# A change to a kernel

A Trainium2 kernel in raw Bass for eight cores. Each change is traced through the code before it is run; then its result is given, and at the end why.

## The inputs

The reference program's inputs, by name, type and shape, before any split over the cores:

~~~text
L0_attn_hidden_states: float32 [8, 1024, 128]
L0_attn_norm_w: float32 [128]
L0_attn_norm_b: float32 [128]
L0_attn_in_proj_w: float32 [512, 128]
L0_attn_conv_w: float32 [256, 1, 4]
L0_attn_conv_b: float32 [256]
L0_attn_x_proj_w: float32 [96, 256]
L0_attn_dt_proj_w: float32 [256, 64]
L0_attn_dt_proj_b: float32 [256]
L0_attn_A_log: float32 [256, 16]
L0_attn_D: float32 [256]
L0_attn_out_proj_w: float32 [128, 256]
L0_ffn_mix_kernel: float32 [3, 128]
L0_ffn_W1: float32 [9, 128, 32]
L0_ffn_b1: float32 [9, 32]
L0_ffn_W2: float32 [9, 32, 128]
L0_ffn_b2: float32 [9, 128]
L0_ffn_Wo1: float32 [128, 32]
L0_ffn_bo1: float32 [32]
L0_ffn_Wo2: float32 [32, 9]
L0_ffn_bo2: float32 [9]
L0_ffn_gamma: float32 [128]
L0_ffn_beta: float32 [128]
~~~

## The kernel

This version passes the check below. Parts that the changes do not touch are left out, as marked.

~~~python
import numpy as np
import concourse.bass as bass
from concourse import mybir
from contextlib import ExitStack
f32 = mybir.dt.float32
bf16 = mybir.dt.bfloat16
ALU = mybir.AluOpType
ACT = mybir.ActivationFunctionType
AX = mybir.AxisListType
CORES, SEQ, DM = 8, 1024, 128
DI, DS, DC, DR = 256, 16, 4, 64
PATHS, PW = 9, 32
P = 128
TILES = SEQ // P
BLK = DI // P
DW = 32
NP = P // DW
# ... lines 18 to 24 stand in the diff
W = BLK * NG
UNITS = NC * W
DVE_N = (0, 1)
ST_RING = 3
# ... lines 29 to 83 stand in the diff
    return s < NG or s % NG in DVE_N
def dve_made(s):
    return sum(on_dve(i) for i in range(s + 1))
# ... lines 87 to 90 left out
class Steps:
    def __init__(self, eng, sem):
        self.eng, self.sem, self.count = eng, sem, 0
    def did(self, ins):
        ins.then_inc(self.sem, 1)
        self.count += 1
    def wait(self):
        self.eng.wait_ge(self.sem, self.count)
def build(nc, x_in, head_in, convw_in, mid_in, tail_in, out):
# ... lines 100 to 104 left out
    with ExitStack() as ctx:
        def sb(name, shape, dt=f32):
            return ctx.enter_context(nc.sbuf_tensor(name, shape, dt))
        def ps(name, shape, dt=f32):
            return ctx.enter_context(nc.psum_tensor(name, shape, dt))
        def sem(name):
            return ctx.enter_context(nc.semaphore(name))
# ... lines 112 to 118 left out
        ident, wx, convb, normw, normb, a_neg, dpar, mix, b1, wo2, bo2, desc, wz = (part(head, HEAD, n) for n in HEAD)
        xpw, dtw, bsel, ssum = (part(mid, MID, n) for n in MID)
        wo, w1, w2, gamma, beta, pathsel32 = (part(tail, TAIL, n) for n in TAIL)
        xpw = xpw.rearrange("p (k n) -> p k n", k=BLK)
        bsel = bsel.rearrange("p (g n) -> p g n", g=2)
        wo = wo.rearrange("p (k m) -> p k m", k=BLK)
        w2 = w2.rearrange("p (k m) -> p k m", k=3)
# ... lines 126 to 128 left out
        ident2 = sb("ident2", [P, P])
        diag_d = sb("diag_d", [P, BLK, P])
        diag_mix = sb("diag_mix", [P, 3, P])
        selrep = sb("selrep", [P, J, NP, DW])
        pathsel = sb("pathsel", [P, 3, P], bf16)
        ones = sb("ones", [PW + 1, P])
# ... lines 135 to 141 left out
        xt = sb("xt", [P, TILES, DM])
# ... lines 143 to 155 left out
        st = sb("st", [P, ST_RING * NG, J * (1 + TM)])
        yc = sb("yc", [P, YC_RING, J * TM])
        g = zs
# ... lines 159 to 174 stand in the diff
        dec = [ps(f"dec{i}", [P, 1024]) for i in range(2)]
        by_bank = ps("by_bank", [P, 1024])
# ... lines 177 to 179 left out
        x_loaded = [sem(f"x_loaded{i}") for i in range(3)]
# ... lines 181 to 184 left out
        tail_loaded = sem("tail_loaded")
# ... lines 186 to 197 left out
        pathsel_ready = sem("pathsel_ready")
# ... lines 199 to 205 left out
        dt_loaded = [[sem(f"dt_loaded{c}_{k}") for k in range(BLK)] for c in range(NC)]
        du_loaded = [[sem(f"du_loaded{c}_{k}") for k in range(BLK)] for c in range(NC)]
# ... lines 208 to 217 left out
        du_ready = sem("du_ready")
        dt_full = sem("dt_full")
# ... lines 220 to 226 stand in the diff
        pool_prod = sem("pool_prod")
        scan_done = sem("scan_done")
# ... lines 229 to 231 left out
        gate_done = sem("gate_done")
        mv_ready = [sem(f"mv_ready{i}") for i in range(4)]
        rs_ready = [sem(f"rs_ready{i}") for i in range(4)]
        choice_copied = sem("choice_copied")
# ... lines 236 to 243 left out
        def full(name, c):
            b, i = JOB_AT[name, c]
            return bank_full[b], i + 1
        def freed(name, c):
            b, i = JOB_AT[name, c]
            return bank_free[b], i + 1
        def bank_of(name, c):
            return banks[JOB_AT[name, c][0]]
        def free_sem(name, c):
            return bank_free[JOB_AT[name, c][0]]
        def full_sem(name, c):
            return bank_full[JOB_AT[name, c][0]]
# ... lines 256 to 266 left out
        def decays_of(s):
            t = CH[s // W]
            return dec[s % 2][:, 0:J * (1 + t)].rearrange("p (j t) -> p j t", j=J)
# ... lines 270 to 277 stand in the diff
            return bank[:, 0:BLK * t].rearrange("p (k t) -> p k t", k=BLK)
        def first_dt(k):
# ... lines 280 to 283 left out
        def _(sp):
            sp.dma_start(xt[:, 0:2, :], x_tok[:, 0:2, :]).then_inc(x_loaded[0], 16)
            sp.dma_start(convr[:, :], convw_in.unsqueeze(0)).then_inc(convr_loaded, 16)
            sp.dma_start(head[:, 0:HEAD_FIRST], head_in[:, 0:HEAD_FIRST]).then_inc(head_loaded, 16)
            sp.dma_start(xt[:, 2:4, :], x_tok[:, 2:4, :]).then_inc(x_loaded[1], 16)
            sp.dma_start(mid[:, :], mid_in).then_inc(mid_loaded, 16)
            sp.dma_start(head[:, HEAD_FIRST:], head_in[:, HEAD_FIRST:]).then_inc(wz_loaded, 16)
            sp.dma_start(xt[:, 4:, :], x_tok[:, 4:, :]).then_inc(x_loaded[2], 16)
            sp.dma_start(tail[:, :], tail_in).then_inc(tail_loaded, 16)
            def store_bc(c):
                sp.wait_ge(*freed("dbl", c))
# ... lines 295 to 304 left out
            def store_rows(c, k):
                cols = slice(k * CH[c], (k + 1) * CH[c])
# ... lines 307 to 310 left out
            def spread(tile, dram, c, k, loaded):
                cols = slice(k * J * CH[c], (k + 1) * J * CH[c])
# ... lines 313 to 348 left out
        def _(pe):
            mm = nc.tensor.matmul
            def take(name, c):
                b, i = JOB_AT[name, c]
                if i > 0:
                    pe.wait_ge(bank_free[b], i)
                elif b >= 2:
                    pe.wait_ge(scan_done, UNITS)
                return banks[b]
            def transpose_tokens(c):
# ... lines 359 to 363 left out
                last.then_inc(full_sem("transpose", c), 1)
# ... lines 365 to 369 left out
            def project_first_x(k):
                name = ("xa", "xb")[k]
                bank = take(name, 0)
                pe.wait_ge(*freed("transpose", 0))
                pe.wait_ge(wcx_ready, k + 1)
                pe.wait_ge(pads_ready, 1)
# ... lines 376 to 382 stand in the diff
                convolve(c, 1, bank[:, 1, :]).then_inc(full_sem("x", c), 1)
            def project_z(c):
                bank = halves(take("z", c), CH[c])
# ... lines 386 to 390 left out
                last.then_inc(full_sem("z", c), 1)
            def project_dbl(c):
# ... lines 393 to 395 left out
                for job in x_jobs(c):
                    pe.wait_ge(*freed(*job))
# ... lines 398 to 400 left out
                last.then_inc(full_sem("dbl", c), 1)
            def project_first_dt():
                pe.wait_ge(*freed("dbl", 0))
                rows = DR + 2 * DS + 1
# ... lines 405 to 407 left out
            def project_dt(c):
                bank = halves(take("dt", c), CH[c])
                pe.wait_ge(*freed("dbl", c))
                rows = DR + 2 * DS + 1
# ... lines 412 to 423 left out
            def project_b(c):
# ... lines 425 to 427 left out
                else:
                    pe.wait_ge(dve_prod, dve_made(W * c - 1))
# ... lines 430 to 433 left out
            def sum_states(s):
                c, k, n = unit(s)
                y = y_of(c)
                if n == 0:
                    if s == 0:
                        pe.wait_ge(diag_ready, 1)
                    else:
                        pe.wait_ge(gate_done, s // NG)
                    mm(y, diag_d[:, k, :], u[:, k, tok(c)], start=True, stop=False)
                pe.wait_ge(cmul_done, s + 1)
                for j in range(J):
# ... lines 445 to 471 stand in the diff
                pe.wait_ge(*freed("x1t", c))
                if c == FFNS[0]:
# ... lines 474 to 537 stand in the diff
                    last = mm(cols[i], hid8[0:PW + PATHS, i * P:(i + 1) * P], w2[0:PW + PATHS, 2, :],
                              start=False, stop=i == b - a - 1)
                last.then_inc(full_sem("Y", c), 1)
# ... lines 541 to 562 left out
            for q in range(2 * STEPS):
# ... lines 564 to 566 left out
                for c in range(1, NC):
                    if q == before(c, "PROJ_B"):
                        project_b(c)
                for c in range(NC):
# ... lines 571 to 576 stand in the diff
                            choice(c)
                        if q == past(c, "SCORES"):
                            scores(c)
                        if q == past(c, "HB"):
# ... lines 581 to 592 stand in the diff
                for c in range(1, NC):
                    if q == before(c, "PROJ_DBL"):
# ... lines 595 to 598 left out
                for c in range(2, NC):
                    if q == before(c, "PROJ_XB"):
                        project_xb(c)
# ... lines 602 to 608 stand in the diff
        def _(act):
            table = nc.scalar.preload_act_table_set
            activate = nc.scalar.activation
            steps = Steps(act, act_step)
            def copy_transposed(c):
                act.wait_ge(*full("transpose", c))
                a, b = TR_TILES[c]
                activate(ht[:, DC - 1 + P * a:DC - 1 + P * b], bank_of("transpose", c)[:, 0:P * (b - a)], ACT.Identity,
                         scale=normw[:, 0:1], bias=normb[:, 0:1]).then_inc(free_sem("transpose", c), 1)
            def silu_first_x(k):
                name = ("xa", "xb")[k]
                act.wait_ge(*full(name, 0))
                activate(u[:, k, tok(0)], bank_of(name, 0)[:, 0:CH[0]], ACT.Silu, bias=convb[:, k:k + 1]
                         ).then_inc(free_sem(name, 0), 1)
            def silu_x(c):
                act.wait_ge(*full("x", c))
# ... lines 625 to 628 left out
            def norm3(c):
                act.wait_ge(nb_ready, FFNS.index(c) + 1)
                for t in range(*FFN_TILES[c]):
                    last = activate(y_out[:, t, :], s_[:, t, :], ACT.Identity, scale=rs[3][:, 0, t:t + 1],
                                    bias=nb[:, t:t + 1])
# ... lines 634 to 646 left out
                         ).then_inc(free_sem("dbl", c), 1)
# ... lines 648 to 662 left out
            def softplus_first(k):
                act.wait_ge(dt_full, k + 1)
                cols = slice(0, CH[0])
# ... lines 666 to 675 left out
            def decays(s, segs):
# ... lines 677 to 687 left out
                cols = decays_of(s)
# ... lines 689 to 696 left out
            def inverse_root(i, group):
                a, b = group
                v = rs[i][:, 1, a:b]
                act.wait_ge(mv_ready[i], LN_GROUPS[i].index(group) + 1)
                steps.did(activate(v, mv[i][:, a:b, 1], ACT.Ln, bias=eps[:, 0:1]))
                steps.wait()
                activate(rs[i][:, 0, a:b], v, ACT.Exp, scale=-0.5).then_inc(rs_ready[i], 1)
# ... lines 704 to 736 stand in the diff
            def z_window(c):
                return min(w for w in windows if w > before(c, "PROJ_Z"))
            def silus(q):
# ... lines 740 to 748 left out
                if q == windows[0]:
                    act.wait_ge(*full("z", 0))
                    activate(zs[:, :, tok(0)], halves(bank_of("z", 0), CH[0]), ACT.Silu).then_inc(free_sem("z", 0), 1)
# ... lines 752 to 772 left out
            for q in range(2 * STEPS):
# ... lines 774 to 776 left out
                for c in range(NC):
                    if c in FFNS:
                        if q == past(c, "OUT3") and c < NC - 1:
                            norm3(c)
                        if q == past(c, "ROOT3"):
                            inverse_root(3, FFN_TILES[c])
                        if q == past(c, "ROOT2"):
                            inverse_root(2, FFN_TILES[c])
                        if q == past(c, "CHOICE"):
# ... lines 786 to 797 stand in the diff
                    copy_last_hidden(last_group)
                    table("natural_log_exp_and_others")
                silus(q)
                for c in range(NC):
                    if c > 0 and q == before(c, "PROJ_DT"):
                        softplus_parts(c)
                    if c > 0 and q == before(c, "PROJ_DBL"):
# ... lines 805 to 811 stand in the diff
            tt, ts = nc.gpsimd.tensor_tensor, nc.gpsimd.tensor_scalar
            steps = Steps(pool, pool_step)
            def inverse_root(i, group):
                a, b = group
                v = rs[i][:, 1, a:b]
                pool.wait_ge(mv_ready[i], LN_GROUPS[i].index(group) + 1)
                steps.did(ts(v, mv[i][:, a:b, 1], EPS, None, ALU.add))
                steps.wait()
                tt(rs[i][:, 0, a:b], v, neg_half[:, a:b], ALU.pow).then_inc(rs_ready[i], 1)
            def product_with_b(s):
                c, k, n = unit(s)
                first = min(i for i in range(NG) if i not in DVE_N)
# ... lines 824 to 879 left out
            pool.wait_ge(tail_loaded, 16)
            nc.gpsimd.tensor_copy(pathsel[:, :, :], pathsel32.rearrange("p (k n) -> p k n", k=3)
                                  ).then_inc(pathsel_ready, 1)
# ... lines 883 to 885 left out
            for q in range(2 * STEPS):
# ... lines 887 to 889 left out
                if odd and 0 < s <= UNITS:
                    if s % NG == 0 and (s - 1) // W + 1 < NC:
                        save_states(s - 1)
                    if s < UNITS:
                        times_c(s - 1)
# ... lines 895 to 905 stand in the diff
            tt, ts, stt = nc.vector.tensor_tensor, nc.vector.tensor_scalar, nc.vector.scalar_tensor_tensor
            steps = Steps(dve, dve_step)
            def statistics(i, group, src):
                a, b = group
                for t in range(a, b):
                    last = nc.vector.bn_stats(bn[i][:, t, :], src(t))
                steps.did(last)
                steps.wait()
                for t in range(a, b):
                    last = nc.vector.bn_aggr(mv[i][:, t, :], bn[i][:, t, :])
                last.then_inc(mv_ready[i], 1)
            def root_ready(i, group):
                dve.wait_ge(rs_ready[i], LN_GROUPS[i].index(group) + 1)
            def normalise(i, t, dst, src):
                return ts(dst, src, mv[i][:, t, 0:1], rs[i][:, 0, t:t + 1], ALU.subtract, ALU.mult)
            def softplus_small(c):
                cols = slice(0, CH[c])
# ... lines 923 to 928 left out
            def softplus_first(k):
                cols = slice(0, CH[0])
# ... lines 931 to 941 left out
                steps.wait()
                tt(dt, dt, t_, ALU.add).then_inc(dt_ready, 1)
                dve.wait_ge(dt_ready, k + 1)
                tt(du, dt, u[:, k, tok(0)], ALU.mult).then_inc(du_ready, 1)
            def copy_first_dbl():
                dve.wait_ge(*full("dbl", 0))
                nc.vector.tensor_copy(xd[0:DR + 2 * DS, 0, 0:CH[0]], bank_of("dbl", 0)[0:DR + 2 * DS, 0:CH[0]]
                                      ).then_inc(free_sem("dbl", 0), 1)
            def last_times_c(s):
# ... lines 951 to 954 left out
                tt(products_of(s), segments(s)[:, :, 1:], bc_of(c)[:, 1, n, :].unsqueeze(1).broadcast_to([P, J, CH[c]]),
                   ALU.mult).then_inc(cmul_done, 1)
            def negative_means(c):
# ... lines 958 to 976 stand in the diff
                    dve.wait_ge(pads_ready, 1)
                    dve.wait_ge(rep_full, 2)
                    dve.wait_ge(bc_loaded[0], 16 * NP)
                if s < NG:
                    tt(segments(s)[:, :, 1:], first_rep(by_bank),
                       bc_of(0)[:, 0, n, :].unsqueeze(1).broadcast_to([P, J, CH[0]]), ALU.mult).then_inc(dve_prod, 1)
# ... lines 983 to 994 left out
            def scan(s):
# ... lines 996 to 1005 left out
                size = J * (1 + CH[c])
# ... lines 1007 to 1009 left out
            def gate(c, k):
                dve.wait_ge(ysum_done, W * c + NG * (k + 1))
                dve.wait_ge(*freed("z", c))
                if c > 0:
# ... lines 1014 to 1036 stand in the diff
                steps.did(tt(e, v, top.unsqueeze(2).broadcast_to(wide), ALU.is_equal))
                steps.wait()
                steps.did(tt(e, e, desc[:, :].unsqueeze(1).broadcast_to(wide), ALU.mult))
# ... lines 1040 to 1054 stand in the diff
                bank = bank_of("Y", c)
                return lambda t: bank[:, (t - a) * DM:(t - a + 1) * DM]
            def norm2_statistics(c):
                dve.wait_ge(*full("Y", c))
                statistics(2, FFN_TILES[c], second_source(c))
            def norm2(c):
                a, b = FFN_TILES[c]
                src = second_source(c)
                bank = bank_of("Y", c)
                dve.wait_ge(mv_ready[2], FFNS.index(c) + 1)
                for t in range(a, b):
                    last = stt(s_[:, t, :], src(t), mv[2][:, t, 0:1], gamma[:, :], ALU.subtract, ALU.mult)
# ... lines 1067 to 1076 stand in the diff
                statistics(3, FFN_TILES[c], lambda t: s_[:, t, :])
            def norm3(c):
                root_ready(3, FFN_TILES[c])
                for t in range(*FFN_TILES[c]):
                    last = normalise(3, t, y_out[:, t, :], s_[:, t, :])
                last.then_inc(out_ready, 1)
            nc.vector.memset(warm, 0.0).then_inc(warm_ready, 1)
            nc.vector.memset(ones[:, :], 1.0)
# ... lines 1085 to 1090 stand in the diff
            last.then_inc(pads_ready, 1)
            def norm0_statistics(i):
                dve.wait_ge(x_loaded[i], 16)
                statistics(0, LN_GROUPS[0][i], lambda t: xt[:, t, :])
# ... lines 1095 to 1102 left out
            for k in range(BLK):
                cols = slice(k * P, (k + 1) * P)
# ... lines 1105 to 1118 left out
            for q in range(2 * STEPS):
# ... lines 1120 to 1126 left out
                for c in range(NC):
                    if c in FFNS:
# ... lines 1129 to 1135 left out
                        if q == past(c, "STAT2"):
                            norm2_statistics(c)
                        if q == past(c, "DVE_KEEP"):
# ... lines 1139 to 1150 stand in the diff
                        norm1_statistics(c)
                    if q == past(c, "GATE1"):
                        gate(c, 1)
# ... lines 1154 to 1158 left out
def kernel(**inputs):
# ... lines 1160 to 1163 left out
    A = {k.replace("L0_", ""): _np.ascontiguousarray(v) for k, v in inputs.items()}
    F = _np.float32
# ... lines 1166 to 1169 left out
    def padded(rows, start, v):
        full = _np.zeros((rows,) + v.shape[1:], F)
        full[start:start + len(v)] = v
        return full
    w1 = _np.concatenate([A["ffn_W1"].transpose(1, 0, 2).reshape(128, 288), A["ffn_Wo1"]], axis=1)
    b1 = padded(384, 0, _np.concatenate([A["ffn_b1"].reshape(288), A["ffn_bo1"]]))
    w2 = padded(384, 0, _np.concatenate([A["ffn_W2"].reshape(288, 128), A["ffn_b2"]]))
# ... lines 1177 to 1183 left out
    pathsel = _np.zeros((128, 384), F)
# ... lines 1185 to 1205 left out
    args = [nc.dram_tensor(name, a.shape, _mybir.dt.float32, kind="ExternalInput").ap() for name, a in feeds[0].items()]
    args.append(nc.dram_tensor("out_y", (1024, 128), _mybir.dt.float32, kind="ExternalOutput").ap())
# ... lines 1208 to 1210 left out
~~~

## The check

Each version is built for the chip and then run in the instruction-level simulator with its race detector on. The run must end, and the outputs must be finite and agree with the reference within bounds. A version can fail by a data race, a semaphore race, a deadlock, NaN or inf, wrong values, a read of memory that it has not written, or a refusal by the build. The simulator fills memory that was never written with NaN and refuses most reads of bytes that still belong to an earlier tile.

## Change 1, to the kernel above

~~~diff
--- before.py
+++ after.py
@@ -18,7 +18,7 @@
 J = P // DW
 NG = DS // NP
 EPS = 1e-5
-CH = [152, 248, 248, 248, 128]
+CH = [156, 248, 248, 248, 124]
 NC = len(CH)
 TM = max(CH)
 START = [sum(CH[:c]) for c in range(NC + 1)]
@@ -29,55 +29,69 @@
 YC_RING = 4
 SUM_LAG = 2
 AHEAD = 2
-TR_TILES = [(0, 2), (2, 4), (4, 6), (6, 7), (7, 8)]
+TR_TILES = [(0, 2), (2, 4), (4, 6), (6, 8)]
 OUT_TILES = [(0, 1), (1, 3), (3, 5), (5, 7), (7, 8)]
-FFN_TILES = [None, (0, 2), (2, 4), (4, 6), (6, 8)]
+EXTRA = {2: 4, 3: 4}
+FFN_TILES = [None, (0, 2), (2, 5), (5, 7), (7, 8)]
+WIDE = max(b - a for a, b in FFN_TILES[1:])
+X1B_FROM = 2
+X1B_TILE = FFN_TILES[X1B_FROM][0]
 FFNS = [c for c in range(NC) if FFN_TILES[c]]
 HEAD = dict(ident=P, wx=DI, convb=BLK, normw=1, normb=1, alog=BLK * J * NG, dpar=BLK, mix=3, b1=3, wo2=PATHS,
             bo2=PATHS, desc=PATHS, wz=DI)
 HEAD_FIRST = sum(HEAD.values()) - DI
 MID = dict(xpw=BLK * (DR + 2 * DS), dtw=DI, bsel=2 * P, ssum=DW)
 TAIL = dict(wo=BLK * DM, w1=PATHS * PW + PW, w2=3 * DM, gamma=DM, beta=DM, pathsel=3 * P)
-BEFORE = dict(TRANSPOSE=-27, PROJ_XA=-23, PROJ_XB=-21, SILU=-19, PROJ_DBL=-18, PROJ_DT=-17, SOFT=-14, POOL_SOFT=-13,
+BEFORE = dict(TRANSPOSE=-24, PROJ_XA=-21, PROJ_XB=-21, SILU=-19, PROJ_DBL=-18, PROJ_DT=-17, SOFT=-15, POOL_SOFT=-12,
               PROJ_Z=-13, PROJ_B=-7)
-PAST = dict(GATE0=-3, GATE1=2, OUT=3, STAT1=3, ROOT1=4, NORM1=5, X1T=6, MIX=7, HB=11, HA=14, HA_ACT=14, SCORES=14,
-            CHOOSE=15, CHOICE=15, KEEP=17, DVE_KEEP=17, SECOND=20, STAT2=24, ROOT2=23, NORM2=26, ROOT3=33, NORM3=34,
-            OUT3=34)
-NEAR = dict(X1B=9, GATE0=-5, GATE1=1, OUT=2, STAT1=4, ROOT1=5, NORM1=6, X1T=6, MIX=10, HB=11, HA=13, HA_ACT=14,
-            SCORES=12, CHOOSE=13, CHOICE=17, KEEP=19, DVE_KEEP=17, SECOND=21, STAT2=21, ROOT2=23, NORM2=26, ROOT3=28,
-            NORM3=37, OUT3=40)
-LAST = dict(X1B=5, GATE0=-6, GATE1=0, OUT=4, STAT1=3, ROOT1=2, NORM1=4, X1T=6, MIX0=4, MIX=6, TABLE=10, HB=11, HA=13,
-            HA_ACT=13, SCORES=13, CHOOSE=11, CHOICE=17, KEEP=20, DVE_KEEP=21, SECOND=26, STAT2=23, ROOT2=33,
-            NORM2=26, ROOT3=37, NORM3=44, OUT3=24)
+PAST = dict(X1B=10, GATE0=-5, GATE1=2, OUT0=2, OUT=2, STAT1=5, ROOT1=5, NORM1=6, X1T=7, MIX=8, HB=11, HA=14,
+            HA_ACT=14, SCORES=13, CHOOSE=15, CHOICE=15, CHOICE8=15, KEEP=18, DVE_KEEP=18, SECOND0=21, SECOND=23,
+            STAT2=24, ROOT2=24, NORM2=26, ROOT3=34, NORM3=36, OUT3=37)
+NEAR = dict(X1B=7, GATE0=-6, GATE1=2, OUT0=2, OUT=2, STAT1=4, ROOT1=3, NORM1=5, X1T=7, MIX=10, HB=11, HA=12,
+            HA_ACT=14, SCORES=13, CHOOSE=13, CHOICE=15, CHOICE8=15, KEEP=17, DVE_KEEP=17, SECOND0=20, SECOND=22,
+            STAT2=23, ROOT2=23, NORM2=24, ROOT3=31, NORM3=30, OUT3=39)
+LAST = dict(X1B=7, GATE0=-7, GATE1=1, OUT0=3, OUT=5, STAT1=3, ROOT1=0, NORM1=5, X1T=6, TABLE=10, HB=14, HA=19,
+            HA_ACT=21, SCORES=15, CHOOSE=13, CHOICE=21, CHOICE8=28, KEEP=22, DVE_KEEP=16, SECOND0=14, SECOND=31,
+            STAT2=21, ROOT2=32, NORM2=27, ROOT3=33, NORM3=28, OUT3=29)
 LATE = 4
-STEPS = UNITS + 1 + max(LAST.values()) // 2
-LASTBANK = dict(HB=2, HA=3, scores=4, choice=5, MA=2, MB=4, Y=6)
-BANK = dict(transpose=0, x=0, dbl=1, dt=0, z=0, out=1, x1t=1, mix=1, HB=1, HA=0, scores=1, choice=1, MA=1, MB=0, Y=0)
+STEPS = UNITS + 1 + max(*LAST.values(), max(NEAR.values()) - 2 * W) // 2
+LASTBANK = dict(out=5, HB=5, HA0=5, scores=3, choice=6, MA0=2, MB=5, Y=4)
+BANK = dict(transpose=1, x=0, dbl=1, dt=0, z=0, out=1, x1t=1, mix=1, HB=1, HA0=0, HA1=0, scores=1, choice=1, MA0=1,
+            MA1=0, MB=0, Y=0)
+MIXW = 40
 PROLOGUE = [("transpose", 0, 0), ("xa", 0, 0), ("xb", 0, 1), ("dbl", 0, 0), ("transpose", 1, 1), ("x", 1, 0),
             ("z", 0, 1)]
 def before(c, name):
     return 2 * W * c + BEFORE[name] + LATE * (c == 1 and name != "PROJ_B")
 def past(c, name):
     return 2 * W * (c + 1) + (PAST, NEAR, LAST)[max(0, c - NC + 3)][name]
+def parts(c, name):
+    a, b = FFN_TILES[c]
+    return [(name + "0", (0, 1))] if 2 * (b - a) * P <= 512 else [(name + "0", (0,)), (name + "1", (1,))]
 def bank_orders():
     order = [(i - 100, 0, 0, name, c, bank) for i, (name, c, bank) in enumerate(PROLOGUE)]
     done = [(name, c) for name, c, _ in PROLOGUE]
     for c in range(NC):
         jobs = [("dt", "PROJ_DT"), ("dbl", "PROJ_DBL"), ("x", "PROJ_XA"), ("z", "PROJ_Z"), ("transpose", "TRANSPOSE")]
         for i, (name, at) in enumerate(jobs):
+            if name == "transpose" and c >= len(TR_TILES):
+                continue
             if (name, c) not in done and (name, c) not in (("x", 0), ("dt", 0)):
                 order.append((before(c, at), NC + i, c, name, c, BANK[name]))
-        jobs = [("MA", "KEEP"), ("MB", "KEEP"), ("Y", "SECOND"), ("choice", "CHOICE"), ("scores", "SCORES"),
-                ("HB", "HB"), ("HA", "HA"), ("mix", "MIX"), ("x1t", "X1T"), ("out", "OUT")]
+        jobs = [("x1t", "X1T"), ("out", "OUT0")]
+        if c in FFNS:
+            jobs = [(name, "KEEP") for name, _ in parts(c, "MA")] + [("MB", "KEEP"), ("Y", "SECOND0"),
+                    ("choice", "CHOICE"), ("scores", "SCORES"), ("HB", "HB")] + [
+                    (name, "HA") for name, _ in parts(c, "HA")] + [("mix", "MIX")] * (c < NC - 1) + jobs
         for i, (name, at) in enumerate(jobs):
-            if name in ("x1t", "out") or c in FFNS and (name, c) != ("mix", NC - 1):
-                bank = LASTBANK.get(name, BANK[name]) if c == NC - 1 else BANK[name]
-                order.append((past(c, at), c, i, name, c, bank))
+            bank = LASTBANK.get(name, BANK[name]) if c == NC - 1 else BANK[name]
+            order.append((past(c, at), c, i, name, c, bank))
     order.sort()
     return [[(name, c) for _, _, _, name, c, b in order if b == bank] for bank in range(7)]
 BANK_JOBS = bank_orders()
 JOB_AT = {job: (b, i) for b, jobs in enumerate(BANK_JOBS) for i, job in enumerate(jobs)}
-LN_GROUPS = [[(0, 2), (2, 4), (4, 8)], OUT_TILES, [t for t in FFN_TILES if t], [t for t in FFN_TILES if t]]
+OUT_ALL = [(a, b + (c in EXTRA)) for c, (a, b) in enumerate(OUT_TILES)]
+LN_GROUPS = [[(0, 2), (2, 4), (4, 8)], OUT_ALL, [t for t in FFN_TILES if t], [t for t in FFN_TILES if t]]
 def unit(s):
     return s // W, s // NG % BLK, s % NG
 def on_dve(s):
@@ -159,16 +173,18 @@
         warm = zs[:, 0, 0:512]
         x1 = sb("x1", [P, TILES, DM])
         x1t = sb("x1t", [P, SEQ + 2])
-        xm = sb("xm", [P, 2, 2 * P])
-        x1b = sb("x1b", [P, 4, DM])
-        hid = sb("hid", [P, 2, 2 * P])
-        hid8 = sb("hid8", [P, 2 * P])
-        tanh_t = sb("tanh_t", [P, 2 * P])
-        oh_t = sb("oh_t", [P, 2 * P], bf16)
+        xm = sb("xm", [P, 2, WIDE * P])
+        x1e = sb("x1e", [P, DM])
+        x1b = sb("x1b", [P, TILES - X1B_TILE, DM])
+        w1m = sb("w1m", [P, 3, PATHS * PW + PW])
+        hid = sb("hid", [P, 2, WIDE * P])
+        hid8 = sb("hid8", [P, WIDE * P])
+        tanh_t = sb("tanh_t", [P, WIDE * P])
+        oh_t = sb("oh_t", [P, WIDE * P], bf16)
         s_ = xt
         y_out = hn
-        hot = sb("hot", [P, 2, PATHS], bf16)
-        score_max = [sb(f"score_max{i}", [P, 2]) for i in range(2)]
+        hot = sb("hot", [P, WIDE, PATHS], bf16)
+        score_max = [sb(f"score_max{i}", [P, WIDE]) for i in range(2)]
         bn = [sb(f"bn{i}", [P, TILES, 6]) for i in range(4)]
         mv = [sb(f"mv{i}", [P, TILES, 2]) for i in range(4)]
         rs = [sb(f"rs{i}", [P, 2, TILES]) for i in range(4)]
@@ -220,7 +236,7 @@
         tanh_done = sem("tanh_done")
         x1b_ready = sem("x1b_ready")
         ident16_ready = sem("ident16_ready")
-        x1_mixed = sem("x1_mixed")
+        w1m_ready = sem("w1m_ready")
         nb_ready = sem("nb_ready")
         decay_done = sem("decay_done")
         dve_prod = sem("dve_prod")
@@ -270,8 +286,19 @@
         def products_of(s):
             t = CH[s // W]
             return yc[:, s % YC_RING, 0:J * t].rearrange("p (j t) -> p j t", j=J)
+        def width(c):
+            a, b = FFN_TILES[c]
+            return P * (b - a)
         def mixed_of(c):
-            return xm[:, FFNS.index(c) % 2, :]
+            return xm[:, FFNS.index(c) % 2, 0:width(c)]
+        def blocks_of(name, c, ks):
+            return bank_of(name, c)[:, 0:len(ks) * width(c)].rearrange("p (k t) -> p k t", k=len(ks))
+        def out_rows(c):
+            a, b = OUT_TILES[c]
+            rows = [(t, P, x1[:, t, :]) for t in range(a, b)]
+            if c in EXTRA:
+                rows.append((b, EXTRA[c], x1e[0:EXTRA[c], :]))
+            return rows
         def y_of(c):
             return y_bank[:, 0:CH[c]]
         def halves(bank, t):
@@ -376,7 +403,7 @@
                 convolve(0, k, bank[:, 0:CH[0]]).then_inc(full_sem(name, 0), 1)
             def project_xa(c):
                 bank = halves(take("x", c), CH[c])
-                pe.wait_ge(*freed("transpose", c))
+                pe.wait_ge(*freed("transpose", min(c, len(TR_TILES) - 1)))
                 convolve(c, 0, bank[:, 0, :])
             def project_xb(c):
                 bank = halves(bank_of("x", c), CH[c])
@@ -445,27 +472,28 @@
                     last = mm(y_bank[DW * j:DW * j + DW, 0:CH[c]], ssum[:, :], products_of(s)[:, j, :],
                               start=False, stop=n == NG - 1)
                 last.then_inc(ysum_done, 1)
-            def project_out(c):
-                if c == 0:
-                    pe.wait_ge(tail_loaded, 16)
-                bank = take("out", c)
-                a, b = OUT_TILES[c]
-                pe.wait_ge(x_loaded[0 if b <= 2 else 1 if b <= 4 else 2], 16)
-                for i, t in enumerate(range(a, b)):
-                    mm(bank[:, i * DM:(i + 1) * DM], ident2[:, :], xt[:, t, :], start=i == 0, stop=False)
-                pe.wait_ge(gate_done, BLK * (c + 1))
-                for i, t in enumerate(range(a, b)):
-                    cols = bank[:, i * DM:(i + 1) * DM]
-                    for k in range(BLK):
-                        last = mm(cols, g[:, k, t * P:(t + 1) * P], wo[:, k, :], start=False,
-                                  stop=t == b - 1 and k == BLK - 1)
-                last.then_inc(full_sem("out", c), 1)
+            def project_out(c, ks):
+                if 0 in ks:
+                    if c == 0:
+                        pe.wait_ge(tail_loaded, 16)
+                    take("out", c)
+                    pe.wait_ge(x_loaded[0 if c == 0 else 1 if c == 1 else 2], 16)
+                cols = bank_of("out", c)[:, :].rearrange("p (i m) -> p i m", m=DM)
+                if 0 in ks:
+                    for i, (t, rows, _) in enumerate(out_rows(c)):
+                        mm(cols[0:rows, i, :], ident2[:, 0:rows], xt[:, t, :], start=i == 0, stop=False)
+                for k in ks:
+                    pe.wait_ge(gate_done, BLK * c + k + 1)
+                    for i, (t, rows, _) in reversed([*enumerate(out_rows(c))]):
+                        last = mm(cols[0:rows, i, :], g[:, k, t * P:t * P + rows], wo[:, k, :], start=False,
+                                  stop=k == BLK - 1 and i == 0)
+                if BLK - 1 in ks:
+                    last.then_inc(full_sem("out", c), 1)
             def transpose_x1(c):
                 bank = take("x1t", c)
                 pe.wait_ge(*freed("out", c))
-                a, b = OUT_TILES[c]
-                for i, t in enumerate(range(a, b)):
-                    last = nc.tensor.transpose(bank[:, i * P:(i + 1) * P], x1[:, t, :], ident[:, :])
+                for i, (t, rows, src) in enumerate(out_rows(c)):
+                    last = nc.tensor.transpose(bank[:, i * P:i * P + rows], src, ident[0:rows, 0:rows])
                 last.then_inc(full_sem("x1t", c), 1)
             def mix_tokens(c):
                 bank = take("mix", c)
@@ -474,64 +502,79 @@
                     pe.wait_ge(mix_ready, 1)
                 a = FFN_TILES[c][0] * P
                 for i in range(3):
-                    last = mm(bank[:, 0:2 * P], diag_mix[:, i, :], x1t[:, a + i:a + i + 2 * P],
+                    last = mm(bank[:, 0:width(c)], diag_mix[:, i, :], x1t[:, a + i:a + i + width(c)],
                               start=i == 0, stop=i == 2)
                 last.then_inc(full_sem("mix", c), 1)
-            def mixed(c):
-                pe.wait_ge(*(freed("mix", c) if c < NC - 1 else (x1_mixed, 2)))
-                return mixed_of(c)
+            def hidden_block(dst, c, cols):
+                if c < NC - 1:
+                    pe.wait_ge(*freed("mix", c))
+                    return mm(dst, w1[:, cols], mixed_of(c), start=True, stop=True)
+                pe.wait_ge(*freed("x1t", c))
+                pe.wait_ge(w1m_ready, 1)
+                a = FFN_TILES[c][0] * P
+                for i in range(3):
+                    last = mm(dst, w1m[:, i, cols], x1t[:, a + i:a + i + width(c)], start=i == 0, stop=i == 2)
+                return last
             def hidden_last(c):
                 bank = take("HB", c)
-                mm(bank[0:2 * PW, 0:2 * P], w1[:, 2 * P:2 * P + 2 * PW], mixed(c), start=True, stop=True
-                   ).then_inc(full_sem("HB", c), 1)
+                hidden_block(bank[0:2 * PW, 0:width(c)], c, slice(2 * P, 2 * P + 2 * PW)
+                             ).then_inc(full_sem("HB", c), 1)
             def hidden(c):
-                bank = halves(take("HA", c), 2 * P)
-                cols = mixed(c)
-                for k in range(2):
-                    last = mm(bank[:, k, :], w1[:, k * P:(k + 1) * P], cols, start=True, stop=True)
-                last.then_inc(full_sem("HA", c), 1)
+                for name, ks in parts(c, "HA"):
+                    take(name, c)
+                    for i, k in enumerate(ks):
+                        last = hidden_block(blocks_of(name, c, ks)[:, i, :], c, slice(k * P, (k + 1) * P))
+                    last.then_inc(full_sem(name, c), 1)
             def scores(c):
                 bank = take("scores", c)
-                for i in range(2):
+                tiles = width(c) // P
+                for i in range(tiles):
                     mm(bank[:, i * PATHS:(i + 1) * PATHS], ones[PW:PW + 1, :], bo2[PW:PW + 1, :], start=i == 0, stop=False)
                 pe.wait_ge(tanh_done, FFNS.index(c) + 1)
-                for i in range(2):
+                for i in range(tiles):
                     last = mm(bank[:, i * PATHS:(i + 1) * PATHS], tanh_t[PW:2 * PW, i * P:(i + 1) * P],
-                              wo2[PW:2 * PW, :], start=False, stop=i == 1)
+                              wo2[PW:2 * PW, :], start=False, stop=i == tiles - 1)
                 last.then_inc(full_sem("scores", c), 1)
             def choice(c):
                 bank = take("choice", c)
                 pe.wait_ge(*freed("scores", c))
                 if c == FFNS[0]:
                     pe.wait_ge(ident16_ready, 1)
-                for i in range(2):
+                for i in range(width(c) // P):
                     last = mm(bank[PW:PW + PATHS, i * P:(i + 1) * P], hot[:, i, :], ident16[:, :], start=True, stop=True)
                 last.then_inc(full_sem("choice", c), 1)
             def masks(c):
-                bank = halves(take("MA", c), 2 * P)
-                pe.wait_ge(choice_copied, FFNS.index(c) + 1)
-                if c == FFNS[0]:
-                    pe.wait_ge(pathsel_ready, 1)
-                for k in range(2):
-                    last = mm(bank[:, k, :], pathsel[PW:PW + PATHS, k, :], oh_t[PW:PW + PATHS, :],
-                              start=True, stop=True)
-                last.then_inc(full_sem("MA", c), 1)
+                chosen = oh_t[PW:PW + PATHS, 0:width(c)]
+                for name, ks in parts(c, "MA"):
+                    take(name, c)
+                    pe.wait_ge(choice_copied, FFNS.index(c) + 1)
+                    if c == FFNS[0]:
+                        pe.wait_ge(pathsel_ready, 1)
+                    for i, k in enumerate(ks):
+                        last = mm(blocks_of(name, c, ks)[:, i, :], pathsel[PW:PW + PATHS, k, :], chosen,
+                                  start=True, stop=True)
+                    last.then_inc(full_sem(name, c), 1)
                 bank = take("MB", c)
-                mm(bank[0:PW, 0:2 * P], pathsel[PW:PW + PATHS, 2, 0:PW], oh_t[PW:PW + PATHS, :],
+                mm(bank[0:PW, 0:width(c)], pathsel[PW:PW + PATHS, 2, 0:PW], chosen,
                    start=True, stop=True).then_inc(full_sem("MB", c), 1)
-            def second(c):
+            def second_first(c):
                 bank = take("Y", c)
                 a, b = FFN_TILES[c]
-                cols = [bank[:, i * DM:(i + 1) * DM] for i in range(4)]
                 for i, t in enumerate(range(a, b)):
-                    mm(cols[i], ident[:, :], x1[:, t, :], start=i == 0, stop=False)
-                    if c < NC - 2:
-                        mm(cols[2 + i], ident[:, :], x1[:, t, :], start=False, stop=False)
-                        mm(cols[2 + i], ones[0:1, :], beta[0:1, :], start=False, stop=False)
-                pe.wait_ge(*freed("MA", c))
-                for i in range(b - a):
-                    for k in range(2):
-                        mm(cols[i], hid[:, k, i * P:(i + 1) * P], w2[:, k, :], start=False, stop=False)
+                    mm(bank[:, i * DM:(i + 1) * DM], ident[:, :], x1[:, t, :], start=i == 0, stop=False)
+                    if c < X1B_FROM:
+                        plus = bank[:, (2 + i) * DM:(3 + i) * DM]
+                        mm(plus, ident[:, :], x1[:, t, :], start=False, stop=False)
+                        mm(plus, ones[0:1, :], beta[0:1, :], start=False, stop=False)
+            def second(c):
+                bank = bank_of("Y", c)
+                a, b = FFN_TILES[c]
+                cols = [bank[:, i * DM:(i + 1) * DM] for i in range(b - a)]
+                for name, ks in parts(c, "MA"):
+                    pe.wait_ge(*freed(name, c))
+                    for i in range(b - a):
+                        for k in ks:
+                            mm(cols[i], hid[:, k, i * P:(i + 1) * P], w2[:, k, :], start=False, stop=False)
                 pe.wait_ge(*freed("MB", c))
                 pe.wait_ge(*freed("choice", c))
                 for i in range(b - a):
@@ -571,6 +614,8 @@
                     if c in FFNS:
                         if q == past(c, "KEEP"):
                             masks(c)
+                        if q == past(c, "SECOND0"):
+                            second_first(c)
                         if q == past(c, "SECOND"):
                             second(c)
                         if q == past(c, "CHOICE"):
@@ -581,12 +626,14 @@
                             hidden_last(c)
                         if q == past(c, "HA"):
                             hidden(c)
-                        if q == past(c, "MIX") and c < NC - 1:
+                        if c < NC - 1 and q == past(c, "MIX"):
                             mix_tokens(c)
                     if q == past(c, "X1T"):
                         transpose_x1(c)
+                    if q == past(c, "OUT0"):
+                        project_out(c, (0,))
                     if q == past(c, "OUT"):
-                        project_out(c)
+                        project_out(c, (1,))
                 for c in range(1, NC):
                     if q == before(c, "PROJ_DT"):
                         project_dt(c)
@@ -602,7 +649,7 @@
                 for c in range(1, NC):
                     if q == before(c, "PROJ_Z"):
                         project_z(c)
-                for c in range(2, NC):
+                for c in range(2, len(TR_TILES)):
                     if q == before(c, "TRANSPOSE"):
                         transpose_tokens(c)
         @block.scalar
@@ -704,33 +751,41 @@
             def copy_x1t(c):
                 act.wait_ge(*full("x1t", c))
                 a, b = OUT_TILES[c]
-                activate(x1t[:, 1 + P * a:1 + P * b], bank_of("x1t", c)[:, 0:P * (b - a)], ACT.Copy
+                if c - 1 in EXTRA:
+                    act.wait_ge(*full("mix", c - 1))
+                size = P * (b - a) + EXTRA.get(c, 0)
+                activate(x1t[:, 1 + P * a:1 + P * a + size], bank_of("x1t", c)[:, 0:size], ACT.Copy
                          ).then_inc(free_sem("x1t", c), 1)
             def copy_mixed(c):
                 act.wait_ge(*full("mix", c))
-                activate(mixed_of(c), bank_of("mix", c)[:, 0:2 * P], ACT.Copy).then_inc(free_sem("mix", c), 1)
+                activate(mixed_of(c), bank_of("mix", c)[:, 0:width(c)], ACT.Copy).then_inc(free_sem("mix", c), 1)
             def copy_last_hidden(c):
                 act.wait_ge(*full("HB", c))
                 if c > FFNS[0]:
                     act.wait_ge(*full("Y", c - 1))
+                cols = slice(0, width(c))
                 bank = bank_of("HB", c)
-                activate(tanh_t[PW:2 * PW, :], bank[PW:2 * PW, 0:2 * P], ACT.Tanh, bias=b1[PW:2 * PW, 2:3]
+                activate(tanh_t[PW:2 * PW, cols], bank[PW:2 * PW, cols], ACT.Tanh, bias=b1[PW:2 * PW, 2:3]
                          ).then_inc(tanh_done, 1)
-                activate(hid8[0:PW, :], bank[0:PW, 0:2 * P], ACT.Identity, bias=b1[0:PW, 2:3]
+                activate(hid8[0:PW, cols], bank[0:PW, cols], ACT.Identity, bias=b1[0:PW, 2:3]
                          ).then_inc(free_sem("HB", c), 1)
             def copy_hidden(c):
-                act.wait_ge(*full("HA", c))
-                if c > FFNS[0]:
-                    act.wait_ge(*full("Y", c - 1))
-                bank = halves(bank_of("HA", c), 2 * P)
-                for k in range(2):
-                    last = activate(hid[:, k, :], bank[:, k, :], ACT.Identity, bias=b1[:, k:k + 1])
-                last.then_inc(free_sem("HA", c), 1)
+                for name, ks in parts(c, "HA"):
+                    act.wait_ge(*full(name, c))
+                    if c > FFNS[0]:
+                        act.wait_ge(*full("Y", c - 1))
+                    for i, k in enumerate(ks):
+                        last = activate(hid[:, k, 0:width(c)], blocks_of(name, c, ks)[:, i, :], ACT.Identity,
+                                        bias=b1[:, k:k + 1])
+                    last.then_inc(free_sem(name, c), 1)
             def copy_choice(c):
                 act.wait_ge(*full("choice", c))
-                rows = slice(PW, PW + PATHS)
-                activate(oh_t[rows, :], bank_of("choice", c)[rows, 0:2 * P], ACT.Copy).then_inc(choice_copied, 1)
-                activate(hid8[rows, :], bank_of("choice", c)[rows, 0:2 * P], ACT.Copy
+                rows, cols = slice(PW, PW + PATHS), slice(0, width(c))
+                activate(oh_t[rows, cols], bank_of("choice", c)[rows, cols], ACT.Copy).then_inc(choice_copied, 1)
+            def copy_choice_again(c):
+                act.wait_ge(*full("choice", c))
+                rows, cols = slice(PW, PW + PATHS), slice(0, width(c))
+                activate(hid8[rows, cols], bank_of("choice", c)[rows, cols], ACT.Copy
                          ).then_inc(free_sem("choice", c), 1)
             last_group = FFNS[-1]
             windows = sorted({before(c, "SILU") for c in range(1, NC)} | {past(c, "HB") for c in FFNS[:-1]})
@@ -786,12 +841,14 @@
                             copy_choice(c)
                         if q == past(c, "HA_ACT"):
                             copy_hidden(c)
-                        if q == past(c, "MIX") and c < NC - 1:
+                        if q == past(c, "CHOICE8"):
+                            copy_choice_again(c)
+                        if c < NC - 1 and q == past(c, "MIX"):
                             copy_mixed(c)
                     if q == past(c, "X1T"):
                         copy_x1t(c)
                     if q == past(c, "ROOT1"):
-                        inverse_root(1, OUT_TILES[c])
+                        inverse_root(1, OUT_ALL[c])
                 if q == past(last_group, "TABLE"):
                     table("silu_and_others")
                 if q == past(last_group, "HB"):
@@ -805,7 +862,7 @@
                         copy_dbl(c)
                     if c > 0 and q == before(c, "PROJ_Z"):
                         copy_z(c)
-                    if c > 1 and q == before(c, "TRANSPOSE"):
+                    if 1 < c < len(TR_TILES) and q == before(c, "TRANSPOSE"):
                         copy_transposed(c)
         @block.gpsimd
         def _(pool):
@@ -895,11 +952,15 @@
                 for c in range(1, NC):
                     if q == before(c, "POOL_SOFT"):
                         softplus_sum(c)
-                for c in (NC - 2, NC - 1):
+                if q == MIXW:
+                    for i in range(3):
+                        last = ts(w1m[:, i, :], w1, mix[:, i:i + 1], None, ALU.mult)
+                    last.then_inc(w1m_ready, 1)
+                for c in range(X1B_FROM, NC):
                     if q == past(c, "X1B"):
                         a, b = FFN_TILES[c]
                         pool.wait_ge(*freed("out", c))
-                        tt(x1b[:, a - TILES + 4:b - TILES + 4, :], x1[:, a:b, :],
+                        tt(x1b[:, a - X1B_TILE:b - X1B_TILE, :], x1[:, a:b, :],
                            beta[:, :].unsqueeze(1).broadcast_to([P, b - a, DM]), ALU.add).then_inc(x1b_ready, 1)
         @block.vector
         def _(dve):
@@ -958,19 +1019,6 @@
                 a, b = FFN_TILES[c]
                 root_ready(3, FFN_TILES[c])
                 stt(nb[:, a:b], mv[3][:, a:b, 0], -1.0, rs[3][:, 0, a:b], ALU.mult, ALU.mult).then_inc(nb_ready, 1)
-            def mix_last(cols):
-                a = FFN_TILES[NC - 1][0] * P
-                dst = mixed_of(NC - 1)[:, cols]
-                for i in range(3):
-                    src = x1t[:, a + cols.start + i:a + cols.stop + i]
-                    if i == 0:
-                        last = ts(dst, src, mix[:, 0:1], None, ALU.mult)
-                    else:
-                        last = stt(dst, src, mix[:, i:i + 1], dst, ALU.mult, ALU.add)
-                    if i < 2:
-                        steps.did(last)
-                        steps.wait()
-                last.then_inc(x1_mixed, 1)
             def product_with_b(s):
                 c, k, n = unit(s)
                 if s == 0:
@@ -1014,23 +1062,30 @@
                     dve.wait_ge(z_ready, c)
                 tt(g[:, k, tok(c)], y_of(c), zs[:, k, tok(c)], ALU.mult).then_inc(gate_done, 1)
             def out_source(c):
-                a, b = OUT_TILES[c]
-                bank = bank_of("out", c)
-                return lambda t: bank[:, (t - a) * DM:(t - a + 1) * DM]
+                return bank_of("out", c)[:, :].rearrange("p (i m) -> p i m", m=DM)
             def norm1_statistics(c):
                 dve.wait_ge(*full("out", c))
-                statistics(1, OUT_TILES[c], out_source(c))
+                src = out_source(c)
+                for i, (t, rows, _) in enumerate(out_rows(c)):
+                    last = nc.vector.bn_stats(bn[1][0:rows, t, :], src[0:rows, i, :])
+                steps.did(last)
+                steps.wait()
+                for t, rows, _ in out_rows(c):
+                    last = nc.vector.bn_aggr(mv[1][0:rows, t, :], bn[1][0:rows, t, :])
+                last.then_inc(mv_ready[1], 1)
             def norm1(c):
-                root_ready(1, OUT_TILES[c])
+                root_ready(1, OUT_ALL[c])
                 src = out_source(c)
-                for t in range(*OUT_TILES[c]):
-                    last = normalise(1, t, x1[:, t, :], src(t))
+                for i, (t, rows, dst) in enumerate(out_rows(c)):
+                    last = ts(dst, src[0:rows, i, :], mv[1][0:rows, t, 0:1], rs[1][0:rows, 0, t:t + 1],
+                              ALU.subtract, ALU.mult)
                 last.then_inc(free_sem("out", c), 1)
             def choose(c):
                 bank = bank_of("scores", c)
-                wide = [P, 2, PATHS]
-                v, e = (bank[:, i:i + 2 * PATHS].rearrange("p (t n) -> p t n", t=2) for i in (0, 64))
-                top, first = (score_max[m][:, :] for m in range(2))
+                tiles = width(c) // P
+                wide = [P, tiles, PATHS]
+                v, e = (bank[:, i:i + tiles * PATHS].rearrange("p (t n) -> p t n", t=tiles) for i in (0, 64))
+                top, first = (score_max[m][:, 0:tiles] for m in range(2))
                 dve.wait_ge(*full("scores", c))
                 steps.did(nc.vector.tensor_reduce(top, v, AX.X, ALU.max))
                 steps.wait()
@@ -1040,15 +1095,18 @@
                 steps.wait()
                 steps.did(nc.vector.tensor_reduce(first, e, AX.X, ALU.max))
                 steps.wait()
-                tt(hot[:, :, :], e, first.unsqueeze(2).broadcast_to(wide), ALU.is_equal
+                tt(hot[:, 0:tiles, :], e, first.unsqueeze(2).broadcast_to(wide), ALU.is_equal
                    ).then_inc(free_sem("scores", c), 1)
             def keep_chosen(c):
-                dve.wait_ge(*full("MA", c))
-                dve.wait_ge(*freed("HA", c))
-                tt(hid[:, :, :], hid[:, :, :], halves(bank_of("MA", c), 2 * P), ALU.mult).then_inc(free_sem("MA", c), 1)
+                cols = slice(0, width(c))
+                for (name, ks), (masks, _) in zip(parts(c, "HA"), parts(c, "MA")):
+                    dve.wait_ge(*full(masks, c))
+                    dve.wait_ge(*freed(name, c))
+                    kept = hid[:, ks[0]:ks[-1] + 1, cols]
+                    tt(kept, kept, blocks_of(masks, c, ks), ALU.mult).then_inc(free_sem(masks, c), 1)
                 dve.wait_ge(*full("MB", c))
                 dve.wait_ge(*freed("HB", c))
-                tt(hid8[0:PW, :], hid8[0:PW, :], bank_of("MB", c)[0:PW, 0:2 * P], ALU.mult
+                tt(hid8[0:PW, cols], hid8[0:PW, cols], bank_of("MB", c)[0:PW, cols], ALU.mult
                    ).then_inc(free_sem("MB", c), 1)
             def second_source(c):
                 a, b = FFN_TILES[c]
@@ -1067,10 +1125,10 @@
                 steps.did(last)
                 root_ready(2, FFN_TILES[c])
                 steps.wait()
-                if c >= NC - 2:
-                    dve.wait_ge(x1b_ready, c - NC + 3)
+                if c >= X1B_FROM:
+                    dve.wait_ge(x1b_ready, c - X1B_FROM + 1)
                 for i, t in enumerate(range(a, b)):
-                    plus = x1b[:, t - TILES + 4, :] if c >= NC - 2 else bank[:, (2 + i) * DM:(3 + i) * DM]
+                    plus = x1b[:, t - X1B_TILE, :] if c >= X1B_FROM else bank[:, (2 + i) * DM:(3 + i) * DM]
                     last = stt(s_[:, t, :], s_[:, t, :], rs[2][:, 0, t:t + 1], plus, ALU.mult, ALU.add)
                 last.then_inc(free_sem("Y", c), 1)
                 dve.wait_ge(*freed("Y", c))
@@ -1085,6 +1143,7 @@
             nc.vector.memset(xd[DR + 2 * DS:DR + 2 * DS + 1, :, :], 1.0).then_inc(ones_ready, 1)
             nc.vector.memset(ht[:, 0:DC - 1], 0.0)
             nc.vector.memset(x1t[:, 0:1], 0.0)
+            nc.vector.memset(mv[1][:, :, :], 1.0)
             nc.vector.memset(x1t[:, SEQ + 1:SEQ + 2], 0.0)
             for s in range(W):
                 last = nc.vector.memset(segments(s)[:, :, 0], 0.0)
@@ -1139,12 +1198,6 @@
                             keep_chosen(c)
                         if q == past(c, "CHOOSE"):
                             choose(c)
-                        if c == NC - 1 and q == past(c, "MIX0"):
-                            dve.wait_ge(*freed("x1t", c - 1))
-                            mix_last(slice(0, P - 1))
-                        if c == NC - 1 and q == past(c, "MIX"):
-                            dve.wait_ge(*freed("x1t", c))
-                            mix_last(slice(P - 1, 2 * P))
                     if q == past(c, "NORM1"):
                         norm1(c)
                     if q == past(c, "STAT1"):
~~~

### Trace

1. The diff in order.
- `CH`: 156, 248, 248, 248, 124, so the starts are 0, 156, 404, 652, 900.
- `TR_TILES`: four groups. `FFN_TILES`: (0,2), (2,5), (5,7), (7,8). `EXTRA` adds 4 rows to out jobs 2 and 3.
- Schedules and banks: new step numbers, `parts` splits HA and MA, out(4) moves to bank 5.
- Buffers: `xm`, `hid`, `hid8`, `tanh_t`, `oh_t`, `hot` and `score_max` widen to 3 tiles. `x1e` and `w1m` are new, `x1b` holds 6 tiles, `w1m_ready` replaces `x1_mixed`.
- PE: `project_out` and `second` are split, and the last hidden block uses `w1m` and `x1t`.
- ACT: sized copies, `copy_choice_again`, and a `mix` wait in `copy_x1t`.
- Pool: builds `w1m` at q=40; x1b starts with c=2.
- DVE: partial-row norm1, memset of `mv[1]`, `mix_last` gone.

2. Do the chunks cover the tokens each job reads? Transposed groups end at 256, 512, 768 and 1024, against chunk ends 156, 404, 652 and 900. Chunk 4 waits on `freed("transpose", 3)`. Out(2) needs tiles 3 and 4 plus tokens 640..643, below 652. Out(3) needs tiles 5 and 6 plus 896..899, ending exactly at 900. Covered.

3. Does the token mix read written columns? FFN(2) reads `x1t` indices 256..641, and 641 is token 640, supplied by the extra 4. FFN(3) reads 640..897, where 897 is token 896, also extra. FFN(4) reads 896..1025, the last zeroed by a memset. `copy_x1t(3)` rewrites 641..644 while mix(2) reads 641. The line `act.wait_ge(*full("mix", c - 1))` orders it: mix(2) is at q=56, the copy at 71. For c=4 it waits mix(3), which exists (q=74).

4. Partial rows in PSUM for out(2). Columns i=0,1 have 128 rows and i=2 has 4. Only i=0 has `start=True`, which per the Trainium skill's PSUM page clears the bank's bits on all four quadrants, so the later identity products overwrite and the `wo` products add. The reversed loop ends at i=0, k=1, and the increment sits there. MATMULs complete in order, so all columns are done.

5. `x1e` is one buffer for c=2 and 3. norm1(3) writes it after `full("out", 3)`, issued by PE after `transpose_x1(2)` at q=55. Transposing [4,128] with `ident[0:4,0:4]` gives [128,4] at bank columns 256..259, and the copy reads 0:260. Nothing unwritten is touched.

6. Are the unwritten rows of `mv[1]` read? `inverse_root(1, (3,6))` reads tile 5 on all partitions, while `bn_aggr` wrote only 0:4. The new memset to 1.0 supplies the rest, finite. `rs[1]` is then written on all rows. stat1(3) rewrites mv tile 5 after norm1(2) waited `rs_ready`. ACT's second write of rs tile 5 follows mv_ready of stat1(3), which follows `full("out",3)`, whose bank 1 take follows freed out(2). For tile 7, ACT has waited `full("x1t",3)`, itself after norm1(3). Both overlaps are ordered.

7. `w1m`. Pool waited `tail_loaded` before the loop. The first load of `mix` precedes the scans Pool has followed by q=40, so the order is transitive. Scaling w1 rows by the per-partition mix equals mixing first. It has 320 columns and `slice(256, 320)` fits. The operands are SBUF and legal on Pool. PE waits `w1m_ready` and `freed("x1t", 4)`, replacing the removed `x1_mixed`.

8. Bank take order against code order. At equal q the key is (chunk, i), with i in PE order: masks, MB, Y, choice, scores, HB, HA, mix, x1t, out. HA0(2) and HA1(2) share bank 0 at q=62: PE waits for the first copy, which `copy_hidden` makes per part before needing the second. MA0(2) is in bank 1; MA1(2) and MB(2) are in bank 0 at q=66. `keep_chosen` frees each part before waiting on MB. Out(3) at 66 in bank 1 follows MA0(2) in both orders. A split of width 384 takes one bank per block, 1536 bytes.

9. Open jobs. Y(1) is held from q=53 to 58, and bank 0's neighbours are z(4) at 51 and HA0(2) at 62. dbl(4) at 46 waits scores(1), freed by choose at 47; that needs scores full at 45 and nothing later from PE. XA and XB now share a step; the lines between are left out, though the take of x belongs to `project_xa` and three lines fit it before `project_xb`.

10. Can a root that precedes its statistics lock ACT? Last: ROOT1 at q=80, STAT1 83, OUT 85. DVE up to 83 needs keep(3) at 81, whose HA copy is at 78 and choice copy at 79, and gate(4,1). PE needs `scan_done` 40. None needs ACT past 80. NEAR: ROOT1 at 67, STAT1 68; decays(34) reuses the slot of scan(32), and they should already be issued, though the issuing line is left out. For the end: DVE keep(4) at 96 waits PE 102, which waits ACT 101, which needs scores freed by DVE 93. STAT2 at 101 waits PE 111, which needs ACT 108. NORM2 at 107 waits ACT 112. NORM3(3) at 94 waits ACT 95. No cycle.

11. Does the loop reach every step? `STEPS` = 40+1+33//2 = 57, so q ends at 113, and ROOT3(4) is 80+33=113. Reached.

12. Tables: silu at 90, tanh at 94, exp after it. ROOT2(3) at 87 and ROOT3(3) at 95 fall outside that interval.

13. WAR on the shared FFN buffers. copy_last_hidden and copy_hidden wait `full("Y", c-1)`. Choice copies follow `full("choice", c)`, issued after second(c-1) (71 before 79, 86 before 101). `hot` is rewritten after `full("scores", c)`, past choice(c-1). `x1b_ready` counts 1, 2, 3 for c=2, 3, 4, and x1b indices run 0..5.

14. Last banks. Bank 5 order is out 83, HB 94, HA0 99, MB 102, the first after `scan_done` 40. Y is in bank 4, scores 3, MA0 2, choice 6, each first take waiting the scans. `xt` tile 5 is read by out(2) and out(3), and overwritten only by norm2(3) afterwards.

15. Space: growth is 1024 (xm) + 512 (x1e) + 1024 (x1b) + 3840 (w1m) + 1024 (hid) + 512 + 512 + 256, about 8.7 KB per partition. The full total cannot be formed from the printed lines.

16. No fault was found. The riskiest new access is the inverse root over `mv[1]` tile 5, closed by `nc.vector.memset(mv[1][:, :, :], 1.0)`, with the x1t overlap closed by the mix wait. What remains is step order around the moved roots and the space total. The forecast is a pass.

Verdict before the run: it passes the check (chance of passing: 77 in 100).

### Result

The version passed the check. It also gave the right result on a Trainium2 chip.

## Why change 1 passed

A near version deadlocked:

~~~text
DeadlockException: Deadlock detected!
simulate(): machine quiescent with 14 timeline(s) still parked — deadlock:
  Core 0: PE waits for ACT, ACT waits for PE.
  Core 0: PE is stuck at I-825 (EventSemaphore, just before kernel.py:544): bank_free1 (Sem130) is 29 and must be >= 30. ACT I-1385 (Activation, kernel.py:788) would add 1, but comes 1 instruction after I-1383, where ACT is stuck; 3 more instructions would add to it.
  Core 0: ACT is stuck at I-1383 (Activation, kernel.py:784): bank_full1 (Sem123) is 29 a
~~~

From that version to this one:

~~~diff
--- before.py
+++ after.py
@@ -43,19 +43,19 @@
 MID = dict(xpw=BLK * (DR + 2 * DS), dtw=DI, bsel=2 * P, ssum=DW)
 TAIL = dict(wo=BLK * DM, w1=PATHS * PW + PW, w2=3 * DM, gamma=DM, beta=DM, pathsel=3 * P)
-BEFORE = dict(TRANSPOSE=-27, PROJ_XA=-23, PROJ_XB=-21, SILU=-19, PROJ_DBL=-18, PROJ_DT=-17, SOFT=-14, POOL_SOFT=-13,
+BEFORE = dict(TRANSPOSE=-24, PROJ_XA=-21, PROJ_XB=-21, SILU=-19, PROJ_DBL=-18, PROJ_DT=-17, SOFT=-15, POOL_SOFT=-12,
               PROJ_Z=-13, PROJ_B=-7)
-PAST = dict(X1B=9, GATE0=-3, GATE1=2, OUT0=3, OUT=3, STAT1=3, ROOT1=4, NORM1=5, X1T=6, MIX=7, HB=11, HA=14, HA_ACT=14, SCORES=14,
-            CHOOSE=15, CHOICE=15, CHOICE8=15, KEEP=17, DVE_KEEP=17, SECOND0=20, SECOND=20, STAT2=24, ROOT2=23, NORM2=26, ROOT3=33, NORM3=34,
-            OUT3=34)
-NEAR = dict(X1B=9, GATE0=-5, GATE1=1, OUT0=2, OUT=2, STAT1=4, ROOT1=5, NORM1=6, X1T=6, MIX=10, HB=11, HA=13, HA_ACT=14,
-            SCORES=12, CHOOSE=13, CHOICE=17, CHOICE8=17, KEEP=19, DVE_KEEP=17, SECOND0=21, SECOND=21, STAT2=21, ROOT2=23, NORM2=26, ROOT3=28,
-            NORM3=37, OUT3=40)
-LAST = dict(X1B=6, GATE0=-6, GATE1=1, OUT0=0, OUT=3, STAT1=3, ROOT1=3, NORM1=4, X1T=5, TABLE=4, HB=7, HA=9,
-            HA_ACT=12, SCORES=8, CHOOSE=9, CHOICE=11, CHOICE8=13, KEEP=12, DVE_KEEP=14, SECOND0=10, SECOND=15, STAT2=16,
-            ROOT2=17, NORM2=18, ROOT3=19, NORM3=20, OUT3=21)
+PAST = dict(X1B=10, GATE0=-5, GATE1=2, OUT0=2, OUT=2, STAT1=5, ROOT1=5, NORM1=6, X1T=7, MIX=8, HB=11, HA=14,
+            HA_ACT=14, SCORES=13, CHOOSE=15, CHOICE=15, CHOICE8=15, KEEP=18, DVE_KEEP=18, SECOND0=21, SECOND=23,
+            STAT2=24, ROOT2=24, NORM2=26, ROOT3=34, NORM3=36, OUT3=37)
+NEAR = dict(X1B=7, GATE0=-6, GATE1=2, OUT0=2, OUT=2, STAT1=4, ROOT1=3, NORM1=5, X1T=7, MIX=10, HB=11, HA=12,
+            HA_ACT=14, SCORES=13, CHOOSE=13, CHOICE=15, CHOICE8=15, KEEP=17, DVE_KEEP=17, SECOND0=20, SECOND=22,
+            STAT2=23, ROOT2=23, NORM2=24, ROOT3=31, NORM3=30, OUT3=39)
+LAST = dict(X1B=7, GATE0=-7, GATE1=1, OUT0=3, OUT=5, STAT1=3, ROOT1=0, NORM1=5, X1T=6, TABLE=10, HB=14, HA=19,
+            HA_ACT=21, SCORES=15, CHOOSE=13, CHOICE=21, CHOICE8=28, KEEP=22, DVE_KEEP=16, SECOND0=14, SECOND=31,
+            STAT2=21, ROOT2=32, NORM2=27, ROOT3=33, NORM3=28, OUT3=29)
 LATE = 4
-STEPS = UNITS + 1 + max(LAST.values()) // 2
-LASTBANK = dict(out=1, HB=2, HA0=3, scores=4, choice=5, MA0=2, MB=4, Y=6)
-BANK = dict(transpose=0, x=0, dbl=1, dt=0, z=0, out=1, x1t=1, mix=1, HB=1, HA0=0, HA1=1, scores=1, choice=1, MA0=1,
+STEPS = UNITS + 1 + max(*LAST.values(), max(NEAR.values()) - 2 * W) // 2
+LASTBANK = dict(out=5, HB=5, HA0=5, scores=3, choice=6, MA0=2, MB=5, Y=4)
+BANK = dict(transpose=1, x=0, dbl=1, dt=0, z=0, out=1, x1t=1, mix=1, HB=1, HA0=0, HA1=0, scores=1, choice=1, MA0=1,
             MA1=0, MB=0, Y=0)
 MIXW = 40
~~~

The easiest place to break was the split of `project_out` into two calls. `take("out", c)` runs at OUT0 and `full` is raised only at OUT, so no other job of that bank may be issued in between. For chunk 4 both `LASTBANK = dict(out=5, ...` and the new step numbers keep this. Out(4) opens bank 5 at q=83 and closes at 85, and HB(4) takes that bank only at 94. Choice(3) is in bank 1, at 79, and MA0(3) at 81, so by the tables bank 1 would have had no job between 83 and 85 either.

The near version had `out=1`, with LAST OUT0=0 and OUT=3 and NEAR CHOICE=17. Out(4) opened bank 1 at 80, choice(3) came at 81, and out(4) could close only at 83. Counted from its tables, 29 bank 1 jobs precede out(4), so out(4) is the 30th and choice(3) the 31st. Its `take` needs `bank_free1` at 30, which requires norm1(4), which needs the second half of out(4), behind choice(3) on PE. The message fits: `bank_free1` is 29, `bank_full1` is 29, and ACT is parked one instruction before the copy that frees the choice. Counting from the hunk headers, which hold for the near version because its one differing hunk keeps its length, line 544 is the product in `choice`, 784 the copy in `copy_choice` and 788 the copy in `copy_choice_again`. The rule comes from the code: banks pass in job order, and PE issues in program order.

The trace in hindsight. The forecast was right. Steps 8 and 14 decided it, by comparing bank order with issue order. Step 14 places out(4) first in bank 5 with HB(4) at 94, and step 10 gives its close at 85. Step 9, on open jobs, tests Y(1) and dbl(4) but does not test the newly split out(4), where the near version hung, so the reason is only partly stated.

Step 9 leans on left-out lines for XA and XB, step 10 on the unprinted decay issue, and step 15 on an unprinted total. The pass settles all three: no deadlock, and the build found room.

To carry over. When a job on a shared PSUM bank is split into an opening and a closing call, list every other job of that bank that the same engine issues between the two. One that comes between and waits for the open job's release deadlocks.
